# A change to a kernel

A Trainium2 kernel in Tile. Each change is traced through the code before it is run; then its result is given, and at the end why.

## The inputs

The reference program's inputs, by name, type and shape:

~~~text
x: float32 [1, 128, 256]
ctx_768: float32 [1, 12544, 192]
L0_xattn_Wq: float32 [256, 256]
L0_xattn_bq: float32 [256]
L0_xattn_Wk: float32 [192, 256]
L0_xattn_bk: float32 [256]
L0_xattn_Wv: float32 [192, 256]
L0_xattn_bv: float32 [256]
L0_xattn_W1: float32 [256, 512]
L0_xattn_b1: float32 [512]
L0_xattn_W2: float32 [512, 256]
L0_xattn_b2: float32 [256]
L0_attn_c_attn_w: float32 [256, 768]
L0_attn_c_attn_b: float32 [768]
L0_attn_c_proj_w: float32 [256, 256]
L0_attn_c_proj_b: float32 [256]
L0_ffn_Wg: float32 [256, 8]
L0_ffn_bg: float32 [8]
L0_ffn_W1: float32 [8, 256, 1024]
L0_ffn_b1: float32 [8, 1024]
L0_ffn_W2: float32 [8, 1024, 256]
L0_ffn_b2: float32 [8, 256]
L1_xattn_Wq: float32 [256, 1024]
L1_xattn_Wk: float32 [192, 1024]
L1_xattn_Wv: float32 [192, 1024]
L1_xattn_Wo: float32 [1024, 256]
L1_xattn_bo: float32 [256]
L1_attn_W: float32 [256, 256]
L1_ffn_router_kernel_DE: float32 [256, 8]
L1_ffn_kernel_gating_EDF: float32 [8, 256, 512]
L1_ffn_kernel_up_EDF: float32 [8, 256, 512]
L1_ffn_kernel_down_EFD: float32 [8, 512, 256]
~~~

## The kernel

This version passes the check below. Parts that the changes do not touch are left out, as marked.

~~~python
from contextlib import ExitStack, contextmanager
import concourse.bass as bass
import concourse.tile as tile
from concourse import mybir
from concourse.masks import make_identity
from concourse._compat import with_exitstack
F32 = mybir.dt.float32
AF = mybir.ActivationFunctionType
ALU = mybir.AluOpType
AX = mybir.AxisListType
P = 128
D = 256
C = 192
SK = 12544
NH = 16
NE = 8
KB = 512
SB = 1024
# ... lines 19 to 25 left out
def perceiver(ctx: ExitStack, tc: tile.TileContext, a: dict, out: bass.AP):
    nc = tc.nc
    const = ctx.enter_context(tc.tile_pool(name="const", bufs=1))
    ring = ctx.enter_context(tc.tile_pool(name="ring", bufs=RING))
    xp = ctx.enter_context(tc.tile_pool(name="xp", bufs=2))
    small = ctx.enter_context(tc.tile_pool(name="small", bufs=4))
    banks = {}
    @contextmanager
    def psum_pool(name, w):
        with tc.tile_pool(name=name, bufs=2, space=bass.MemoryType.PSUM) as pool:
            banks["pool"], banks["w"] = pool, w
            yield pool
    def ps_s(name):
        return banks["pool"].tile([P, 2, KB], F32, tag="s", name=name)
    def ps_w(name):
        return banks["pool"].tile([P, KB], F32, tag="w", name=name, bufs=banks["w"])
    def slot(name):
        return ring.tile([P, 2 * KB], F32, tag="p", name=name)
    def slot_weight(name, ap):
        k, n = ap.shape
# ... lines 46 to 48 left out
    ps_wide, ps_t, ps_mm = ps_s, ps_w, ps_w
    def weight(pool, name, ap, tag=None):
        k, n = ap.shape
# ... lines 52 to 54 left out
    def context_weight(pool, name, ap):
        n = ap.shape[1]
        lo = pool.tile([P, n], F32, tag=name + "_lo", name=name + "_lo")
        hi = pool.tile([P, n], F32, tag=name + "_hi", name=name + "_hi")
        nc.sync.dma_start(lo, ap[0:P, :])
        nc.sync.dma_start(hi[0:64, :], ap[P:C, :])
        nc.sync.dma_start(hi[64:P, :], ap[P:C, :])
        return lo, hi
# ... lines 63 to 77 left out
    for u in range(2):
        nc.vector.tensor_reduce(
            parity[:, u : u + 1], headmask.rearrange("p (i u) -> p u i", u=2)[:, u, :], AX.X, ALU.add
# ... lines 81 to 94 left out
    def add_row(ps, off, n, start=False, rows=rows):
        nc.tensor.matmul(ps, ones[0:1, :], rows[0:1, off : off + n], start=start, stop=True)
# ... lines 97 to 99 left out
    def layernorm(x, name, bank=None):
# ... lines 101 to 106 left out
        if bank is None:
            table(AF.Exp, name + "_table")
# ... lines 109 to 112 left out
        return xn, transposed(xp, xn, 2, name + "T", tag="xnT", bank=bank)
    def transposed(pool, t, n, name, tag, bank=None, **kw):
        tT = pool.tile([P, n, P], F32, tag=tag, name=name, **kw)
        for g in range(0, n, 4):
            m = min(4, n - g)
            pt = ps_t(f"{name}_ps{g}") if bank is None else bank
# ... lines 119 to 122 left out
    def residual(x, ps, name):
        y = xp.tile([P, D], F32, tag="x", name=name)
        nc.vector.tensor_tensor(y, ps, x, ALU.add)
        return y
    def normalised(pool, acc, hd, name):
# ... lines 128 to 130 left out
        nc.vector.tensor_tensor(
            o, acc[:, :, 0:hd], rden.unsqueeze(2).to_broadcast([P, NH, hd]), ALU.mult
        )
        return o.rearrange("p h d -> p (h d)")
    NS = (SK + SB - 1) // SB
    def load_context(pool, name, s, bufs, queue=None, place=None):
        k0 = s * SB
        n = min(SB, SK - k0)
        h = n // 2
        if place is None:
            lo = pool.tile([P, SB], F32, tag="ctx_lo", name=name + "_lo", bufs=bufs)
            hi = pool.tile([P, SB // 2], F32, tag="ctx_hi", name=name + "_hi", bufs=bufs)
        else:
            lo, hi = place(name + "_lo"), place(name + "_hi")
        queue = queue or nc.sync
        queue.dma_start(lo[:, :n], a["ctxT"][0:P, k0 : k0 + n])
        for r in range(2):
            queue.dma_start(
# ... lines 149 to 166 stand in the diff
        def tiled():
            for kc in range(h // P):
                ks = slice(kc * P, (kc + 1) * P)
# ... lines 170 to 183 stand in the diff
        m = src.shape[1]
        for i in range(m):
            nc.tensor.transpose(pt[:, i * P : (i + 1) * P], src[:, i, :], ident)
        return pt[:, : m * P].rearrange("p (m q) -> p m q", q=P)
    def spread_column(dst, col):
        nc.tensor.transpose(dst, col.to_broadcast([P, P]), ident)
    def evacuated(i, dst, src):
        if i:
            nc.scalar.copy(dst, src)
        else:
            nc.vector.tensor_copy(dst, src)
    def router(logits, name, then=None):
        nmax = small.tile([P, 1], F32, tag="r_nmax", name=name + "_nmax")
        nc.vector.tensor_reduce(nmax, logits, AX.X, ALU.max, negate=True)
        pr = small.tile([P, NE], F32, tag="r_e", name=name + "_e")
        nc.scalar.activation(pr, logits, AF.Exp, bias=nmax)
        tot = small.tile([P, 1], F32, tag="r_tot", name=name + "_tot")
        nc.vector.tensor_reduce(tot, pr, AX.X, ALU.add)
        rtot = small.tile([P, 1], F32, tag="r_rtot", name=name + "_rtot")
        nc.vector.reciprocal(rtot, tot)
        if then is not None:
# ... lines 205 to 208 left out
        for i in range(2):
            m = small.tile([P, 1], F32, tag=f"r_m{i}", name=f"{name}_m{i}")
            nc.vector.tensor_reduce(m, prob, AX.X, ALU.max)
            at = small.tile([P, NE], F32, tag=f"r_at{i}", name=f"{name}_at{i}")
            nc.vector.scalar_tensor_tensor(at, prob, m, rank, ALU.is_equal, ALU.mult)
            first = small.tile([P, 1], F32, tag=f"r_first{i}", name=f"{name}_first{i}")
            nc.vector.tensor_reduce(first, at, AX.X, ALU.max)
            oh = small.tile([P, NE], F32, tag=f"r_oh{i}", name=f"{name}_oh{i}")
            nc.vector.tensor_scalar(oh, at, first, None, ALU.is_equal)
            best.append((m, oh))
            if i == 0:
                rest = small.tile([P, NE], F32, tag="r_rest", name=name + "_rest")
                nc.vector.scalar_tensor_tensor(rest, oh, -2.0, prob, ALU.mult, ALU.add)
                prob = rest
        return best
    def combined(best, ws, scale, name):
# ... lines 225 to 227 left out
        nc.vector.scalar_tensor_tensor(w2, best[1][1], ws[1], w, ALU.mult, ALU.add)
# ... lines 229 to 231 left out
    with tc.tile_pool(name="l0w", bufs=1) as lw:
# ... lines 233 to 238 left out
        with tc.tile_pool(name="l0x", bufs=1) as work, ExitStack() as ps0:
            pp = ps0.enter_context(psum_pool("ps0", 2))
            AHEAD, LAG = 4, 13
            NV = 5
            sbs = [(j, s) for j in range(2) for s in range(NS)]
            groups = [(m, g) for m, (j, s) in enumerate(sbs) for g in range(min(SB, SK - s * SB) // 256)]
            per_octet = len(groups) // 2
            first = [t % per_octet % 10 == 0 for t in range(len(groups))]
            last = [t + 1 == len(groups) or first[t + 1] for t in range(len(groups))]
            range_of, start_of = [], []
            for t in range(len(groups)):
                if first[t]:
                    start_of.append(t)
                range_of.append(len(start_of) - 1)
            last_of = [t for t in range(len(groups)) if last[t]]
            kTs, ps, mx, spreads, kept, os, deferred = {}, {}, {}, {}, {}, {}, {}
# ... lines 255 to 265 left out
            def queries(j, xnT, pq):
# ... lines 267 to 271 left out
                nc.vector.tensor_scalar(
                    qT, pq[:, :P], cols[:, COL_BQ + j : COL_BQ + j + 1], 0.25, ALU.add, ALU.mult
# ... lines 274 to 276 left out
            def bank_m(name):
                return pp.tile([P, KB], F32, tag="m", name=name, bufs=1)
            def bank_o(name):
                return pp.tile([P, KB], F32, tag="o", name=name, bufs=1)
# ... lines 281 to 284 left out
            def pieces(t):
# ... lines 286 to 289 left out
                if g == 0:
                    ctxs[m] = load_context(work, f"x0_ctx{m}", s, 2, None if m else nc.scalar)
                    kTs[m] = work.tile([P, SB], F32, tag="kT", name=f"x0_kT{m}", bufs=3)
                lo, hi, h = ctxs[m]
# ... lines 294 to 296 left out
                filling = t < LAG - 1 + AHEAD
                def keys_out(r, src):
                    dst = kTs[m][:, r * h : (r + 1) * h]
                    if filling:
                        nc.scalar.activation(dst, src[:, :h], AF.Identity, bias=bias)
                    else:
                        nc.vector.tensor_scalar(dst, src[:, :h], bias, None, ALU.add)
# ... lines 304 to 307 left out
                def first_half(kind, make, w, evacuate):
                    bank = spare if kind == "v" and m < 2 else None
                    unit = make(f"x0_{kind}{m}", w, ctxs[m], j, bank)
                    tiled, whole, out = work_of[kind]
                    tiled.append(unit[1])
                    whole.append(lambda: unit[2](0))
                    out.append(lambda: evacuate(0, unit[0][0]))
                    deferred[m, kind] = lambda: unit[2](1), lambda: evacuate(1, unit[0][1])
                def second_half(kind):
                    for part, f in zip(work_of[kind][1:], deferred.pop((m, kind))):
                        part.append(f)
                short = s == NS - 1
                if g == 0:
                    first_half("k", project_keys, xwk, keys_out)
                if g == 1 or short:
                    second_half("k")
                if g == 2 or short:
                    first_half("v", project_values, xwv, values_out)
# ... lines 326 to 328 left out
            def scores(t):
                m, g = groups[t]
                st = [ps_s(f"x0_s{t}_{k}") for k in range(2)]
                for c in range(2):
                    ks = slice((2 * g + c) * P, (2 * g + c + 1) * P)
                    for i in range(4):
                        rs = slice(32 * i, 32 * i + 32)
                        nc.tensor.matmul(
                            st[i // 2][:, i % 2, 256 * c : 256 * c + 256], kTs[m][rs, ks],
                            qz[rs, sbs[m][0]].rearrange("p u q -> p (u q)"), start=True, stop=True,
                        )
                return st
            def keep(t, st):
                b = range_of[t]
                ps[t] = [slot(f"x0_p{t}_{k}") for k in range(2)]
                if t == start_of[b] + 1:
                    mx[b] = work.tile([P, 2, 2, KB], F32, tag="mx", name=f"x0_mx{b}")
                for k in range(2):
                    nc.scalar.copy(ps[t][k], st[k].rearrange("p a n -> p (a n)"))
                    if first[t]:
                        continue
                    m = mx[b][:, 1 - k]
                    old = ps[t - 1][1 - k].rearrange("p (a n) -> p a n", a=2) if t == start_of[b] + 1 else m
                    if b:
                        nc.vector.tensor_tensor(m, st[1 - k], old, ALU.max)
                if b == 0 and not first[t]:
                    for k in range(2):
                        m = mx[b][:, k]
                        new, old = (ps[i][k].rearrange("p (a n) -> p a n", a=2) for i in (t, t - 1))
                        nc.vector.tensor_tensor(m, new, old if t == 1 else m, ALU.max)
            def fold(b):
                spreads[b] = work.tile([P, 4, 256], F32, tag="spread", name=f"x0_spread{b}", bufs=2)
                for k in (1, 0):
                    dst, m = spreads[b][:, 2 * k : 2 * k + 2], mx[b][:, k].rearrange("p a (c n) -> p a c n", c=2)
                    if last_of[b] - start_of[b] < 9:
                        nc.vector.tensor_reduce(dst, m.rearrange("p a c n -> p a n c"), AX.X, ALU.max)
                    else:
                        nc.vector.tensor_tensor(dst, m[:, :, 0], m[:, :, 1], ALU.max)
# ... lines 367 to 395 left out
            def shift(engine, t, k, banks, by):
                if banks.stop > banks.start:
                    v = ps[t][k].rearrange("p (a c n) -> p a c n", a=2, c=2)[:, banks]
                    n = banks.stop - banks.start
                    engine.tensor_tensor(v, v, by[:, banks].unsqueeze(2).to_broadcast([P, n, 2, 256]), ALU.add)
# ... lines 401 to 406 left out
            def exponent(t, k):
                nc.scalar.activation(ps[t][k], ps[t][k], AF.Exp)
            def attend(t):
                m, g = groups[t]
                b = range_of[t]
                if first[t]:
                    os[b] = bank_o(f"x0_o{b}")
                p = ps.pop(t)
                v = vs[m % NV]
                for c in range(2):
                    for u in range(2):
                        for i in range(4):
                            n0 = KB * (i % 2) + 256 * c + P * u
                            nc.tensor.matmul(
                                os[b][32 * i : 32 * i + 32, u * P : (u + 1) * P],
                                v[:, 2 * g + c, 17 * (2 * i + u) : 17 * (2 * i + u) + 32],
                                p[i // 2][:, n0 : n0 + P],
                                start=(first[t] and c == 0 and u == 0), stop=(last[t] and c == 1),
                                skip_group_check=True,
                            )
# ... lines 427 to 452 left out
            with tc.manual_schedule():
                tiled, whole, k_out = pieces(0)
# ... lines 455 to 457 left out
                _, xnT = layernorm(x, "ln0", early[:, 0])
# ... lines 459 to 462 left out
                for t in range(len(groups) + LAG + 1):
# ... lines 464 to 469 left out
                    spread = range_spread(b) if b is not None else None
# ... lines 471 to 485 left out
                    ahead = [f for n in behind(t) for f in pieces(n)]
# ... lines 487 to 512 left out
            with tc.manual_schedule():
                xw1 = slot_weight("xw1", a["L0_xattn_W1"])
                xw2 = slot_weight("xw2", a["L0_xattn_W2"])
                pb = ps_mm("bvb_ps")
# ... lines 517 to 521 left out
                firstk, pairs = {}, {}
                def load_pair(n):
                    hi = slot(f"k0_hi{n}")
                    for s in range(n, min(n + 2, NS)):
                        k0, h = s * SB, min(SB, SK - s * SB) // 2
                        lo = slot(f"k0_lo{s}")
# ... lines 528 to 534 left out
                def first_keys():
                    for s in range(NS):
                        h = pairs[s][2]
                        pk, tiled, whole = project_keys(f"k0_{s}", kw, pairs[s], 0)
# ... lines 539 to 592 left out
                _, xnT = layernorm(x, "ln1")
        def expert_weights(e):
            return (
                [slot_weight(f"f0_w1_{e}_{c}", a["L0_ffn_W1"][e, c * P : (c + 1) * P]) for c in range(2)],
                [slot_weight(f"f0_w2_{e}_{c}", a["L0_ffn_W2"][e, c * 512 : (c + 1) * 512]) for c in range(2)],
            )
        experts = {}
        with tc.tile_pool(name="l0a", bufs=1) as work, tc.manual_schedule():
# ... lines 601 to 605 left out
            for j in (0, 2, 1, 3):
# ... lines 607 to 612 left out
                if j < 2:
                    qT = work.tile([P, P], F32, tag="qT", name=f"a0_qT{j}", bufs=2)
                    nc.vector.tensor_scalar(qT, pq[:, :P], b, 0.25, ALU.add, ALU.mult)
# ... lines 616 to 619 left out
            pv = ps_mm("a0_pv")
            for c in range(2):
                nc.tensor.matmul(pv[:, :D], xnT[:, c, :], caw[c][:, 0, 2 * D : 3 * D], start=(c == 0), stop=False)
            add_row(pv[:, :D], ROW_AV, D)
# ... lines 624 to 628 left out
            for g in range(2):
                for u in range(2):
                    for i in range(4):
                        rs = slice(32 * i, 32 * i + 32)
                        nc.tensor.matmul(
                            st[i // 2][:, i % 2, 2 * g + u, :], qz[rs, g, u, :], kT[rs, g, :], start=True, stop=True
                        )
            ps = []
            fill(1)
            for k in range(2):
                sm = work.tile([P, 8, P], F32, tag="sm", name=f"a0_sm{k}", bufs=2)
                nc.vector.tensor_tensor(
                    sm, st[k].rearrange("p a b n -> p (a b) n"), causal.unsqueeze(1).to_broadcast([P, 8, P]), ALU.add
# ... lines 642 to 644 left out
                p = work.tile([P, 8, P], F32, tag="ap", name=f"a0_p{k}", bufs=2)
                for e in range(8):
                    nc.scalar.activation(p[:, e], sm[:, e], AF.Exp, bias=nmax[:, e : e + 1])
                ps.append(p)
# ... lines 649 to 651 left out
            nc.vector.tensor_copy(v[:, :, 0:16], pv[:, :D].rearrange("p (h d) -> p h d", d=16))
            fill(4)
            load_pair(8)
            for g in range(2):
                pT = transposed(
                    work, ps[g].rearrange("p e n -> p (e n)"), 8, f"a0_pT{g}", tag="apT", bufs=2
# ... lines 658 to 679 left out
    lw = ctx.enter_context(tc.tile_pool(name="l1w", bufs=1))
# ... lines 681 to 685 left out
    with tc.tile_pool(name="l0f", bufs=2) as work, tc.manual_schedule():
        experts[2] = expert_weights(2)
        _, xnT = layernorm(x, "ln2")
# ... lines 689 to 702 left out
        def between(e, st):
            hb = work.tile([P, 8, P], F32, tag="hb", name=f"f0_hb{e}")
            b1 = cols[:, COL_B1 + 8 * e : COL_B1 + 8 * e + 8]
            nc.vector.tensor_tensor(hb, st, b1.unsqueeze(2).to_broadcast([P, 8, P]), ALU.add)
# ... lines 707 to 718 left out
        nc.vector.tensor_scalar(den, best[0][0], best[1][0], 1e-6, ALU.add, ALU.add)
# ... lines 720 to 722 left out
        hT = between(0, st)
        for e in range(NE):
            if e + 1 < NE:
                st = up(e + 1)
                nextT = between(e + 1, st)
# ... lines 728 to 735 left out
            if e == 0:
                pb = ps_mm("f0_pb")
                nc.tensor.matmul(pb[:, :D], weT, b2, start=True, stop=True)
                x = residual(x, pb[:, :D], "x3_b")
            if e + 3 < NE:
                experts[e + 3] = expert_weights(e + 3)
            elif e == NE - 1:
# ... lines 743 to 745 left out
            nc.vector.scalar_tensor_tensor(y, py[:, :D], we[:, e : e + 1], x, ALU.mult, ALU.add)
            x = y
            hT = nextT
    with tc.tile_pool(name="l1x", bufs=1) as work:
        ywk = context_weight(work, "ywk", a["L1_xattn_Wk"])
        ywv = context_weight(work, "ywv", a["L1_xattn_Wv"])
        PASSES, LAG = NH // 2, NS + 1
        periods = [(j, s) for j in range(PASSES) for s in range(NS)]
        NP = len(periods)
        ctxs, kTs, vs, ps, mx, sums, spreads, os = {}, {}, {}, {}, {}, {}, {}, {}
        folded, negm, final, ywo = {}, {}, {}, []
        qT = work.tile([P, 8, P], F32, name="x1_qT")
        with tc.manual_schedule():
            ywq = [slot_weight(f"ywq{c}", a["L1_xattn_Wq"][c * P : (c + 1) * P]) for c in range(2)]
            fill(2)
            _, xnT = layernorm(x, "ln3")
            fill(1)
            def queries(j0, j1):
                pq = ps_mm(f"x1_pq{j0}")
                for j in range(j0, j1):
                    for c in range(2):
                        nc.tensor.matmul(
                            pq[:, (j - j0) * P : (j - j0 + 1) * P], ywq[c][:, 0, j * P : (j + 1) * P],
                            xnT[:, c, :], start=(c == 0), stop=(c == 1),
                        )
                nc.vector.tensor_scalar(
                    qT[:, j0:j1, :].rearrange("p j n -> p (j n)"), pq[:, : (j1 - j0) * P], 0.125, None, ALU.mult
                )
            queries(0, 1)
        oT = work.tile([P, 8, P], F32, name="x1_oT")
        def tiles_of(s):
            n = min(SB, SK - s * SB) // P
            return [(0, 4), (4, 4)] if n == 8 else [(0, n)]
# ... lines 779 to 790 stand in the diff
                    nc.scalar.copy(dst, pk[r][:, :h])
# ... lines 792 to 803 stand in the diff
                )
            return tiled, whole, out
        def scores(t):
            j, s = periods[t]
            sts = []
            for i, (c0, n) in enumerate(tiles_of(s)):
                st = ps_s(f"x1_s{t}_{i}")
                for c in range(n):
                    ks = slice((c0 + c) * P, (c0 + c + 1) * P)
                    for u in range(2):
                        rs = slice(64 * u, 64 * u + 64)
                        nc.tensor.matmul(
                            st[:, u, c * P : (c + 1) * P], kTs[t][rs, ks], qT[rs, j, :], start=True, stop=True
                        )
                sts.append(st[:, :, : n * P])
# ... lines 819 to 825 stand in the diff
                mx[j] = work.tile([P, 2, KB], F32, tag="mx", name=f"x1_mx{j}")
            def copy(i):
                nc.scalar.copy(scores_kept(ps[t][i], sts[i].shape[2] // P), sts[i])
            def maximum(i):
                n = sts[i].shape[2] // P
                if s == 0 and i == 0:
# ... lines 832 to 846 stand in the diff
                between()
            if len(sts) == 2:
                maximum(1)
                copy(1)
            maximum(0)
        def fold(j):
            folded[j] = work.tile([P, 2, P], F32, tag="folded", name=f"x1_folded{j}")
            nc.vector.tensor_reduce(folded[j], mx[j].rearrange("p a (c q) -> p a q c", q=P), AX.X, ALU.max)
        def pass_maximum(j):
            pt = turned(ps_w(f"x1_mt{j}"), folded[j])
            negm[j] = small.tile([P, 2], F32, tag="negm", name=f"x1_negm{j}")
            nc.vector.tensor_reduce(negm[j], pt, AX.X, ALU.max, negate=True)
        def pass_spread(j):
            spreads[j] = work.tile([P, 2, P], F32, tag="spread", name=f"x1_spread{j}", bufs=2)
            if j == PASSES - 1:
# ... lines 862 to 885 stand in the diff
            o = final["both"][:, 0] if whole else ps_w(f"x1_o{t}")
            total = sum(n for c0, n in tiles_of(s))
            for p, (c0, n) in zip(ps[t], tiles_of(s)):
                for c in range(n):
                    for u in range(2):
                        us = slice(64 * u, 64 * u + 64)
                        n0 = KB * u + c * P
                        nc.tensor.matmul(
                            o[us, 0:P], vs[t][:, c0 + c, us], p[:, n0 : n0 + P],
                            start=(c0 + c == 0 and (s == 0 or not whole)),
                            stop=(c0 + c == total - 1 and (s == NS - 1 or not whole)), skip_group_check=True,
                        )
            return o
# ... lines 899 to 905 stand in the diff
                total = final["sums"]
                if s == NS - 1:
                    return
                if s == 0 and i == 0:
                    nc.vector.tensor_copy(total, scores_kept(p, n))
                    return
                if (s, i) == (NS - 2, len(tiles) - 1):
                    sums[j] = work.tile([P, 2, KB], F32, tag="wide", name="x1_allsums")
                nc.vector.tensor_tensor(sums.get(j, total), scores_kept(p, n), total, ALU.add)
                return
            v = p.rearrange("p (a c q) -> p a q c", a=2, q=P)[:, :, :, :n]
            part = work.tile([P, 2, P], F32, tag="part", name=f"x1_part{t}_{i}", bufs=3)
            nc.vector.tensor_reduce(part, v, AX.X, ALU.add)
            if s == 0 and i == 0:
                sums[j] = part
                return
            total = work.tile([P, 2, P], F32, tag="sums", name=f"x1_sums{t}_{i}", bufs=2)
            nc.gpsimd.tensor_tensor(total, sums[j], part, ALU.add)
            sums[j] = total
        def attended(t, o):
            j, s = periods[t]
            if j == PASSES - 1:
                return
            if s == 0:
                os[j] = work.tile([P, P], F32, tag="o", name=f"x1_oacc{j}", bufs=2)
                nc.vector.tensor_copy(os[j], o[:, 0:P])
            else:
                nc.vector.tensor_tensor(os[j], o[:, 0:P], os[j], ALU.add)
        def pass_end(j):
            pd = ps_w(f"x1_den{j}")
            parts = [(sums[j], c) for c in range(sums[j].shape[2] // P)]
            if j == PASSES - 1:
                n = tiles_of(NS - 1)[0][1]
                parts += [(scores_kept(ps[NP - 1][0], n), c) for c in range(n)]
            for i, (part, c) in enumerate(parts):
                for u in range(2):
                    nc.tensor.matmul(
                        pd[64 * u : 64 * u + 64, 0:P], ones[:, 0:64], part[:, u, c * P : (c + 1) * P],
                        start=(i == 0), stop=(i == len(parts) - 1), skip_group_check=True,
                    )
            if j < PASSES - 1:
                nc.vector.reciprocal(pd[:, 0:P], pd[:, 0:P])
                nc.vector.tensor_tensor(oT[:, j, :], os[j], pd[:, 0:P], ALU.mult)
            else:
                os[j] = work.tile([P, P], F32, tag="o", name=f"x1_rden{j}", bufs=2)
                nc.vector.reciprocal(os[j], pd[:, 0:P])
        def projected(j0, j1):
            for j in range(j0, j1):
# ... lines 954 to 961 stand in the diff
                if before == NP - 1:
                    pass_end(PASSES - 1)
                o = attend(before) if 0 <= before else None
                if 0 < t <= NP and periods[t - 1][1] == NS - 1:
                    pass_spread(periods[t - 1][0])
                if t == NP + 1:
                    context(t)
                    ywo.extend(
                        slot_weight(f"ywo{i}", a["L1_xattn_Wo"][512 * i : 512 * i + 512]) for i in range(2)
                    )
                if t == NP + 3:
                    for c in range(2):
                        nc.tensor.matmul(
                            final["both"][:, 1, D : 2 * D], ones, awT[:, c, :], start=(c == 0), stop=(c == 1)
                        )
                    projected(0, PASSES - 1)
                if t != NP + 1 and (NS <= t + 1 < NP or 0 <= e + 1 < NP):
                    context(t)
                k = keys(t + 1) if NS <= t + 1 < NP else None
                if t < NS:
                    kTs[t] = firstk[t]
                v = values(e + 1) if 0 <= e + 1 < NP else None
                sts = scores(t) if live else None
# ... lines 985 to 988 left out
                if 0 <= e < NP and periods[e][1] == 0:
                    shifted(e)
                if 0 <= e + 1 < NP and periods[e + 1][1]:
                    shifted(e + 1)
                late = 0 <= e < NP and periods[e][1] < 2
                if 0 <= e < NP and not late:
                    exponents(e)
                    if e == NP - 1:
                        table(AF.Sqrt, "ln4_table0")
                if o is not None:
                    added(before, 0)
                    if not end:
                        added(before, 1)
                    attended(before, o)
                short = k and v and periods[t + 1][1] == NS - 1
# ... lines 1004 to 1011 left out
                if live:
                    keep(t, sts, evicted if short else None)
                if t < NS:
# ... lines 1015 to 1017 left out
                if end:
                    fold(periods[t][0])
                if late:
                    exponents(e)
                if short:
                    k[2](0)
                elif k and v:
# ... lines 1025 to 1028 left out
                final_v = v and t == NP - 1
# ... lines 1030 to 1033 left out
                if end:
                    pass_maximum(periods[t][0])
                if o is not None:
                    if end:
                        added(before, 1)
                    del ps[before]
# ... lines 1040 to 1044 left out
                if 0 < before and periods[before - 1][1] == NS - 1:
                    pass_end(periods[before - 1][0])
            nc.vector.tensor_tensor(oT[:, PASSES - 1, :], final["both"][:, 0, 0:P], os[PASSES - 1], ALU.mult)
            projected(PASSES - 1, PASSES)
            py = final["both"][:, 1]
            add_row(py[:, :D], ROW_BO, D)
            x = residual(x, py[:, :D], "x4")
            wsum = final["both"][:, 1, D : 2 * D]
    with tc.tile_pool(name="l1a", bufs=1) as work, tc.manual_schedule():
        xn, xnT = layernorm(x, "ln4")
        ps = ps_mm("a1_ps")
        for c in range(2):
            nc.tensor.matmul(ps[:, :P], xnT[:, c, :], xnT[:, c, :], start=(c == 0), stop=(c == 1))
        nmax = small.tile([P, 1], F32, tag="s_nmax", name="a1_nmax")
        nc.vector.tensor_reduce(nmax, ps[:, :P], AX.X, ALU.max, negate=True)
# ... lines 1060 to 1062 left out
        nc.scalar.activation(ex, ps[:, :P], AF.Exp, bias=nb, scale=1.0 / 16.0)
        table(AF.Sqrt, "ln5_table0")
        tot = small.tile([P, 1], F32, tag="s_tot", name="a1_tot")
        nc.vector.tensor_reduce(tot, ex, AX.X, ALU.add)
# ... lines 1067 to 1073 left out
        nc.vector.tensor_reduce(vs, vac, AX.X, ALU.add)
# ... lines 1075 to 1077 left out
        nc.vector.tensor_reduce(ss, sp, AX.X, ALU.add)
        ss1 = small.tile([P, 1], F32, tag="s_ss1", name="a1_ss1")
        nc.vector.tensor_scalar(ss1, ss, 1e-9, None, ALU.add)
        rs = small.tile([P, 1], F32, tag="s_rs", name="a1_rs")
        nc.vector.reciprocal(rs, ss1)
        spn = work.tile([P, P], F32, name="a1_spn")
        nc.vector.tensor_scalar(spn, sp, rs, None, ALU.mult)
# ... lines 1085 to 1091 left out
        nc.vector.scalar_tensor_tensor(y, wsum, vs1, x, ALU.mult, ALU.add)
        x = y
    with tc.tile_pool(name="l1f", bufs=2) as work, tc.manual_schedule():
        _, xnT = layernorm(x, "ln5")
# ... lines 1096 to 1125 left out
        nc.scalar.activation(e2, dif, AF.Exp)
        table(AF.Silu, "f1_table")
        den = small.tile([P, 1], F32, tag="den", name="f1_den")
        nc.vector.tensor_scalar(den, e2, 1.0, None, ALU.add)
# ... lines 1130 to 1133 left out
        for e in range(NE):
# ... lines 1135 to 1143 left out
            nc.vector.scalar_tensor_tensor(y, py[:, :D], we[:, e : e + 1], x, ALU.mult, ALU.add)
# ... lines 1145 to 1189 left out
~~~

## The check

Each version is built for the chip and then run in the instruction-level simulator with its race detector on. The run must end, and the outputs must be finite and agree with the reference within bounds. A version can fail by a data race, a semaphore race, a deadlock, NaN or inf, wrong values, a read of memory that it has not written, or a refusal by the build. The simulator fills memory that was never written with NaN and refuses most reads of bytes that still belong to an earlier tile. Tile gives a tile its slot at its first write; tiles of one tag take their slots in the order in which the code first writes them, while other ready work may be reordered; a deadlock over slots is found when the kernel is built.

## Change 1, to the kernel above

~~~diff
--- before.py
+++ after.py
@@ -149,18 +149,18 @@
                 hi[64 * r : 64 * r + 64, :h], a["ctxT"][P:C, k0 + r * h : k0 + (r + 1) * h]
             )
         return lo, hi, h
-    def project_keys(name, wk, cx, j, bank=None):
+    def project_keys(name, wk, cx, j, bank=None, ahead=True):
         lo, hi, h = cx
         ps = [(bank or ps_w)(f"{name}_{r}") for r in range(2)]
         js = slice(j * P, (j + 1) * P)
         def tiled():
             for r in range(2):
                 rs = slice(64 * r, 64 * r + 64)
-                nc.tensor.matmul(ps[r][:, :h], wk[1][rs, js], hi[rs, :h], start=True, stop=False)
+                nc.tensor.matmul(ps[r][:, :h], wk[1][rs, js], hi[rs, :h], start=ahead, stop=not ahead)
         def whole(r):
-            nc.tensor.matmul(ps[r][:, :h], wk[0][:, js], lo[:, r * h : (r + 1) * h], start=False, stop=True)
+            nc.tensor.matmul(ps[r][:, :h], wk[0][:, js], lo[:, r * h : (r + 1) * h], start=not ahead, stop=ahead)
         return ps, tiled, whole
-    def project_values(name, wv, cx, j, bank=None):
+    def project_values(name, wv, cx, j, bank=None, ahead=True):
         lo, hi, h = cx
         ps = [(bank or ps_w)(f"{name}_{r}") for r in range(2)]
         js = slice(j * P, (j + 1) * P)
@@ -170,14 +170,14 @@
                 for r in range(2):
                     rs = slice(64 * r, 64 * r + 64)
                     nc.tensor.matmul(
-                        ps[r][:, ks], hi[rs, ks], wv[1][rs, js], start=(kc == 0), stop=False,
+                        ps[r][:, ks], hi[rs, ks], wv[1][rs, js], start=(ahead and kc == 0), stop=not ahead,
                         skip_group_check=True,
                     )
         def whole(r):
             for kc in range(h // P):
                 nc.tensor.matmul(
                     ps[r][:, kc * P : (kc + 1) * P], lo[:, r * h + kc * P : r * h + (kc + 1) * P],
-                    wv[0][:, js], start=False, stop=True, skip_group_check=True,
+                    wv[0][:, js], start=(not ahead and kc == 0), stop=ahead, skip_group_check=True,
                 )
         return ps, tiled, whole
     def turned(pt, src):
@@ -779,12 +779,12 @@
         def context(t):
             place = slot if t >= NP and (t - NP) % 3 == 2 else None
             ctxs[t] = load_context(work, f"x1_ctx{t}", (t + 1) % NS, 2, place=place)
-        def keys(t):
+        def keys(t, ahead=True):
             j, s = periods[t]
             kTs[t] = work.tile([P, SB], F32, tag="kT", name=f"x1_kT{t}", bufs=2)
             cx = ctxs[t - 1]
             h = cx[2]
-            pk, tiled, whole = project_keys(f"x1_k{t}", ywk, cx, j)
+            pk, tiled, whole = project_keys(f"x1_k{t}", ywk, cx, j, ahead=ahead)
             def out(r):
                 dst = kTs[t][:, r * h : (r + 1) * h]
                 if r:
@@ -792,12 +792,12 @@
                 else:
                     nc.vector.tensor_copy(dst, pk[r][:, :h])
             return tiled, whole, out
-        def values(t):
+        def values(t, ahead=True):
             j, s = periods[t]
             vs[t] = work.tile([P, 8, P], F32, tag="v", name=f"x1_v{t}", bufs=3)
             cx = ctxs[t + LAG - 2]
             n = cx[2] // P
-            pv, tiled, whole = project_values(f"x1_v{t}", ywv, cx, j)
+            pv, tiled, whole = project_values(f"x1_v{t}", ywv, cx, j, ahead=ahead)
             def out(r):
                 nc.scalar.copy(
                     vs[t][:, r * n : (r + 1) * n, :].rearrange("p k d -> p (k d)"), pv[r][:, : n * P]
@@ -819,7 +819,7 @@
             return sts
         def scores_kept(p, n):
             return p.rearrange("p (a n) -> p a n", a=2)[:, :, : n * P]
-        def keep(t, sts, between=None):
+        def keeping(t, sts):
             j, s = periods[t]
             ps[t] = [slot(f"x1_p{t}_{i}") for i in range(len(sts))]
             if s == 0:
@@ -832,15 +832,19 @@
                     return
                 old = scores_kept(ps[t][0], 4) if s == 0 else mx[j][:, :, : n * P]
                 nc.vector.tensor_tensor(mx[j][:, :, : n * P], sts[i], old, ALU.max)
-            if j == 0:
-                for i in range(len(sts)):
-                    copy(i)
-                for i in range(len(sts)):
-                    if s or i:
-                        n = sts[i].shape[2] // P
-                        m = mx[j][:, :, : n * P]
-                        old = scores_kept(ps[t][0], 4) if s == 0 else m
-                        nc.vector.tensor_tensor(m, scores_kept(ps[t][i], n), old, ALU.max)
+            def first_maximum(i):
+                if s or i:
+                    n = sts[i].shape[2] // P
+                    m = mx[j][:, :, : n * P]
+                    old = scores_kept(ps[t][0], 4) if s == 0 else m
+                    nc.vector.tensor_tensor(m, scores_kept(ps[t][i], n), old, ALU.max)
+            return copy, maximum if j else first_maximum
+        def keep(t, sts, between=None):
+            copy, maximum = keeping(t, sts)
+            if periods[t][0] == 0:
+                for f in (copy, maximum):
+                    for i in range(len(sts)):
+                        f(i)
                 return
             copy(0)
             if between is not None:
@@ -862,24 +866,38 @@
                 final["sums"] = ps_s("x1_sums")
                 final["both"] = ps_s("x1_both")
             pb = ps_w(f"x1_mb{j}")
-            if j == PASSES - 1:
-                final["spread"] = pb
+            final["spread"] = pb
             for u in range(2):
                 spread_column(pb[:, u * P : (u + 1) * P], negm[j][:, u : u + 1])
             nc.scalar.copy(spreads[j].rearrange("p u q -> p (u q)"), pb[:, : 2 * P])
+        done = set()
+        def once(*what):
+            new = what not in done
+            done.add(what)
+            return new
+        def shift(t, i, beside=False):
+            j, s = periods[t]
+            tiles = tiles_of(s)
+            if i >= len(tiles) or not once("shift", t, i):
+                return
+            n = tiles[i][1]
+            v = ps[t][i].rearrange("p (a c q) -> p a c q", a=2, q=P)[:, :, :n, :]
+            engine, by = nc.gpsimd, spreads[j]
+            if beside:
+                engine, by = nc.vector, final["spread"][:, : 2 * P].rearrange("p (u q) -> p u q", q=P)
+            engine.tensor_tensor(v, v, by.unsqueeze(2).to_broadcast([P, 2, n, P]), ALU.add)
         def shifted(t):
             j, s = periods[t]
-            for i, (p, (c0, n)) in enumerate(zip(ps[t], tiles_of(s))):
-                v = p.rearrange("p (a c q) -> p a c q", a=2, q=P)[:, :, :n, :]
-                engine, by = nc.gpsimd, spreads[j]
-                if j == PASSES - 1 and (i == 0 or s == 0):
-                    engine, by = nc.vector, final["spread"][:, : 2 * P].rearrange("p (u q) -> p u q", q=P)
-                engine.tensor_tensor(v, v, by.unsqueeze(2).to_broadcast([P, 2, n, P]), ALU.add)
+            for i in range(2):
+                shift(t, i, j == PASSES - 1 and (i == 0 or s == 0))
+        def exponent(t, i):
+            tiles = tiles_of(periods[t][1])
+            if i < len(tiles) and once("exponent", t, i):
+                v = scores_kept(ps[t][i], tiles[i][1])
+                nc.scalar.activation(v, v, AF.Exp)
         def exponents(t):
-            j, s = periods[t]
-            for p, (c0, n) in zip(ps[t], tiles_of(s)):
-                v = scores_kept(p, n)
-                nc.scalar.activation(v, v, AF.Exp)
+            for i in range(2):
+                exponent(t, i)
         def attend(t):
             j, s = periods[t]
             whole = j == PASSES - 1
@@ -899,7 +917,7 @@
         def added(t, i):
             j, s = periods[t]
             tiles = tiles_of(s)
-            if i >= len(tiles):
+            if i >= len(tiles) or not once("added", t, i):
                 return
             p, n = ps[t][i], tiles[i][1]
             if j == PASSES - 1:
@@ -954,8 +972,158 @@
                 nc.tensor.matmul(
                     final["both"][:, 1, :D], oT[:, j, :], ywo[j // 4][:, j % 4, :], start=(j == 0), stop=False
                 )
+        through = []
+        rest = []
+        def two_periods(t):
+            at = periods[t][1]
+            ends, ends_later, begins = at == NS - 1, at == NS - 2, at == 0
+            b = [t - LAG, t + 1 - LAG]
+            nx = [u + 2 for u in b]
+            j = periods[t][0] - begins
+            def first_part():
+                os_ = []
+                for u in b[: 1 if begins else 2]:
+                    if u >= 0:
+                        os_.append((u, attend(u)))
+                while through:
+                    pass_end(through.pop())
+                return os_
+            def taken(os_):
+                for u, o in os_:
+                    attended(u, o)
+                    del ps[u]
+                    if periods[u][1] == NS - 1:
+                        through.append(periods[u][0])
+            os_ = first_part()
+            context(t)
+            context(t + 1)
+            if not ends and not begins:
+                for u in nx[: 1 if ends_later else 2]:
+                    shifted(u)
+            kTs[t] = kTs.get(t) or firstk[t]
+            sts = scores(t)
+            k, v = keys(t + 1), values(t + 1 - NS)
+            k[0]()
+            v[0]()
+            if not begins:
+                while rest:
+                    added(*rest.pop(0))
+            taken(os_)
+            copy, maximum = keeping(t, sts)
+            copy(0)
+            two = len(sts) == 2
+            if begins:
+                maximum(1)
+                copy(1)
+                pass_maximum(j)
+                k[1](0)
+                pass_spread(j)
+                k[1](1)
+                shift(b[1], 0, True)
+                shift(b[1], 1)
+                for u in nx:
+                    shifted(u)
+                for r in range(2):
+                    k[2](r)
+                while rest:
+                    added(*rest.pop(0))
+                exponent(b[1], 0)
+                for f in v[1:]:
+                    for r in range(2):
+                        f(r)
+                added(b[1], 0)
+                exponent(b[1], 1)
+                added(b[1], 1)
+                exponent(nx[0], 0)
+                added(nx[0], 0)
+                exponent(nx[0], 1)
+            elif ends:
+                maximum(0)
+                fold(j)
+                for r in range(2):
+                    k[1](r)
+                pass_maximum(j)
+                for r in range(2):
+                    k[2](r)
+                v[1](0)
+                pass_spread(j)
+                v[1](1)
+                for r in range(2):
+                    v[2](r)
+                shift(nx[0], 0, True)
+                shift(nx[0], 1)
+                shifted(nx[1])
+                exponents(nx[0])
+                for i in range(2):
+                    added(nx[0], i)
+            else:
+                for f in (k, v):
+                    for r in range(2):
+                        f[1](r)
+                if ends_later:
+                    k[2](1)
+                    for r in range(2):
+                        v[2](r)
+                maximum(1)
+                copy(1)
+                if ends_later:
+                    k[2](0)
+                    maximum(0)
+                    exponents(nx[0])
+                    for i in range(2):
+                        added(nx[0], i)
+                else:
+                    maximum(0)
+                    exponent(nx[0], 0)
+                    for r in range(2):
+                        k[2](r)
+                    exponent(nx[0], 1)
+                    for r in range(2):
+                        v[2](r)
+                    exponents(nx[1])
+                    for i in range(2):
+                        added(nx[0], i)
+                    added(nx[1], 0)
+            k, v = keys(t + 2, False), values(t + 2 - NS, False)
+            for f in (k, v):
+                for r in range(2):
+                    f[1](r)
+            if begins:
+                late = [(b[1], attend(b[1]))]
+            k[0]()
+            v[0]()
+            if ends:
+                exponent(nx[1], 0)
+            for r in range(2):
+                k[2](r)
+            for r in range(2):
+                v[2](r)
+            if begins:
+                taken(late)
+                added(nx[0], 1)
+            elif ends:
+                added(nx[1], 0)
+            elif not ends_later:
+                added(nx[1], 1)
+            sts = scores(t + 1)
+            copy, maximum = keeping(t + 1, sts)
+            copy(0)
+            if ends or begins:
+                exponents(nx[1])
+                rest.extend((nx[1], i) for i in range(2))
+            if len(sts) == 2:
+                maximum(1)
+                copy(1)
+            maximum(0)
+            if ends_later:
+                fold(j)
+        PAIRED = range(NS - 1, NP - 2)
         with tc.manual_schedule():
             for t in range(NP + LAG):
+                if t in PAIRED:
+                    if (t - PAIRED[0]) % 2 == 0:
+                        two_periods(t)
+                    continue
                 before, live = t - LAG, t < NP
                 e = before + 1
                 end = live and periods[t][1] == NS - 1
~~~

### Trace

1. The diff, hunk by hunk.
 - `project_keys` and `project_values` gain `ahead`. It swaps which of `tiled` and `whole` carries `start`; these are tag "w" PSUM tiles.
 - `keys` and `values` pass `ahead` on (tags "kT" and "v").
 - `keep` is split into `keeping` and `keep` (ring tag "p", tag "mx").
 - `pass_spread` sets `final["spread"]` in every pass.
 - `once`, `shift`, `exponent` and `exponents` work on the kept scores in place. `added` is guarded by `once` (tags "part", "sums").
 - `two_periods` and `PAIRED` run two periods at a time, with new orders on the compute engines.

2. Constants. NS = ceil(12544/1024) = 13, and the last s has 256 columns. PASSES = 8, NP = 104, LAG = 14. `PAIRED = range(12, 102)` gives 45 pairs, (12,13) to (100,101). t=12 has at=12 (`ends`), t=24 at=11 (`ends_later`), t=26 at=0 (`begins`), t=38 `ends` again, t=100 at=9 (plain).

3. Does `ahead=False` start each bank once? Keys: `whole(r)` starts with `start=not ahead`, then `tiled` adds with `stop`. Values: `start=(not ahead and kc == 0)` clears the bank's bits, so columns kc=1..3 find clear bits and overwrite; `tiled` then adds. The Trainium skill's PSUM page says `first_mm` clears the whole bank and that an unflagged matmul overwrites where the bit is clear. In the second half `f[1](r)` precedes `k[0]()` and `v[0]()`, and `tiled` comes first in the first half. The sums hold.

4. Context indices. At t=12 `context(12)` and `context(13)` load s=0 and s=1. `keys(13)` and `values(0)` read `ctxs[12]`; `keys(14)` and `values(1)` read `ctxs[13]`. With bufs=2, the readers of `ctxs[t-2]` are in the previous pair. At t=12 `kTs.get(12)` is None, so `firstk[12]` serves; later keys come from `keys`. This closes.

5. Is `mx` finished before `fold`? In `ends`, t=12 is pass 0 with one score tile: `copy(0)`, then `first_maximum(0)` reads the copy, then `fold`. `mx[1]` is created at `keeping(13)`, later. In `ends_later`, `fold(j)` follows the last `maximum(0)`. For s=0, `maximum(1)` reads `ps[t][0]`, written by the `copy(0)` before it. Good.

6. Is every period shifted, exponentiated and added before `attend`? A plain pair handles nx = t-12 and t-11, attended as b in the next pair. In `ends_later` only nx[0] is handled; nx[1] becomes b[1] of `begins`, which shifts it, exponentiates it and attends it late. At t=100, 88 and 89 are done; the old loop at t=102 attends 88, shifts 90, and `once` skips repeats. Nothing is omitted.

7. Tag "sums", bufs=2. In `begins`, `added(b[1],1)` takes the free slot, and `added(nx[0],0)` needs the slot of the previous pass's last total. That total is held until `pass_end` in the next pair's `first_part`. Does GpSimd block something `pass_end` needs? The gpsimd shifts of b[1] and nx stand before that add, and of GpSimd's work the TensorE attends need only those shifts. `part` (3 slots) recycles through the first add. This wait resolves across engines.

8. Tag "v", bufs=3. `begins` holds vs[t-13] until the late attend. vs[t-12] takes t-15's slot, and vs[t-11], written after the late attend, takes t-14's, read in `first_part`. No loop.

9. Tag "w". A `ps_s` tile is [P,2,512] fp32, two banks, with bufs=2: four banks. Of the eight banks on the PSUM page, at most four remain for "w", whatever the unprinted argument is.

10. `ends`, by hand (t=38). `o0` and `o1` take two slots and pk0, pk1 the other two. pv0 and pv1 wait for the DVE `attended` calls, which need nothing from later TensorE work. Then `k[1](0)`, `k[1](1)`, and `pass_maximum` needs a fifth tile. All four are held, but both key groups are complete and ScalarE's `k[2](1)` follows only `copy(0)`, so it frees pk1. The transpose proceeds, and `k[2](0)` on VectorE frees pk0 after the reduce. This resolves.

11. `begins`, by hand (t=26). `first_part` attends b[0]=12 only: `o0`. `k[0]()` loops `for r in range(2)` and writes pk0 and pk1. `v[0]()` writes pv0 and pv1; the last takes `o0`'s slot after `taken`. ctxs[26] is s=1, h=512, so all four groups are full. Now four tiles are live, and all are half-made: `whole` has run for none. Next in the code is `pass_maximum(j)`, whose `turned(ps_w(...), folded[j])` is a TensorE transpose into a fifth "w" tile.

12. Who can free a bank for it? pk0 and pk1 end with `k[2](r)`, which reads after `k[1](r)`; pv0 and pv1 end with `v[2](r)` after `v[1](r)`. On TensorE, `k[1](0)` stands directly after `pass_maximum(j)`, and `k[1](1)` after `pass_spread(j)`, which itself needs `negm` from that transpose and a further "w" tile. So the transpose waits for an evacuation, the evacuation for `k[1]`, and `k[1]` stands behind the transpose on the same engine. Unlike step 10, no complete group is left for ScalarE to drain.

13. Could reordering break the cycle? `k[1](0)` is not a first write and is ready. However, the loop is inside `tc.manual_schedule()`, whose body is not printed; its name suggests the written engine order is kept. If blocked work were bypassed, `k[1](0)` could run first and the cycle would open. The Trainium skill does not say.

14. Remaining operands. `shift(..., True)` has VectorE read one PSUM tensor and one SBUF tensor, which is legal; gpsimd shifts read `spreads[j]` in SBUF. Ring "p" needs at most 27 slots (t-13..t in `begins`), as in the old end period. RING is left out.

15. Weighing. Flags, indices and the gpsimd waits close. The one cycle found is the fifth "w" tile in `begins`, first met at t=26. It is certain if the written TensorE order holds. The forecast is a slot deadlock found at build; the remaining doubt is whether the scheduler may pass the blocked transpose.

Verdict before the run: it deadlocks (chance of passing: 32 in 100).

### Result

The version deadlocked.

~~~text
DeadlockException: Deadlock detected!
Tile x1_ctx28_lo_7542 (needed by I-7544, InstDMACopy from kernel.py::146) is waiting for a slot of tag 'ctx_lo' of pool 'l1x' (bufs=2); all of that tag's slots are held by x1_ctx26_lo_7329, x1_ctx27_lo_7334.
Tile x1_mt1_7380 (needed by I-7381, InstMatmult from kernel.py::186) is waiting for a slot of tag 'w' of pool 'ps1' (bufs=4); all of that tag's slots are held by x1_k27_0_7358, x1_k27_1_7359, x1_v14_0_7361, x1_v14_1_7362.
If the tiles on a line above must be live at the same time, raise bufs= for their tag or give some of them another tag.
  line 1354, in kernel: with tile.TileContext(nc) as tc:
~~~

## Trying a fix

Steps 11 and 12 found it: `x1_mt1` is the fifth tile of `w` (bufs=4), behind `x1_k27_0`, `x1_k27_1`, `x1_v14_0`, `x1_v14_1`; `x1_ctx28_lo` waits behind it. The late `attend(b[1])` repeats the slip before `k[0]()`. Complete and drain keys first.

~~~diff
--- before.py
+++ after.py
@@ -1016,14 +1016,14 @@
                 maximum(1)
                 copy(1)
+                for r in range(2):
+                    k[1](r)
+                k[2](1)
                 pass_maximum(j)
-                k[1](0)
                 pass_spread(j)
-                k[1](1)
                 shift(b[1], 0, True)
                 shift(b[1], 1)
                 for u in nx:
                     shifted(u)
-                for r in range(2):
-                    k[2](r)
+                k[2](0)
                 while rest:
                     added(*rest.pop(0))
@@ -1089,8 +1089,8 @@
                 for r in range(2):
                     f[1](r)
+            k[0]()
+            v[0]()
             if begins:
                 late = [(b[1], attend(b[1]))]
-            k[0]()
-            v[0]()
             if ends:
                 exponent(nx[1], 0)
~~~

ScalarE drains the second key tile before its `pass_spread` copy, so the transpose gets a slot; the spread tile can take that slot after the reduce. The late attend now follows `tiled`, so a drained key tile gives it a bank. Tags "v" and "kT" keep their counts. The GpSimd wait on "sums" ends at the next pair's `pass_end`. Unprinted RING and paths first reached after t=26 remain the risk, but their traced waits close. Chance of passing: 83 in 100.

The patched version passed the check.

The pass confirms that the patched order builds and meets the check; it was not run on a chip. The patch cures the fault for the check. It gives up placing the maximum's transpose before `k[1](0)`, the spread's transposes between the two `k[1]` calls, and the late attend before `tiled`. The paired periods remain. No run tested the moved late attend alone.

## Why change 1 failed

The deciding rule is that, under a fixed schedule, a tile must not be first written while every slot of its tag holds an unfinished group whose remaining matmuls stand later on the same engine. It comes from the code's order and the message's slot list.

In the kernel before the change, the printed loop calls `attend(before)` ahead of `keys` and `values`, and places `pass_maximum` after the block that calls `k[2]`. Lines 1025 to 1028 are left out, so it is only likely that they drain the groups there.

On a chip. The build stops while the instructions are being ordered, so no program exists and nothing reaches a chip.

The trace in hindsight. Steps 11 and 12 decided it and hold, and `bufs=4` confirms step 9's bound. Step 13's doubt is settled for this build: the blocked transpose was not bypassed. That step could only go by the name `manual_schedule()`, and step 14's ring count had no printed `RING` to meet. The trace stopped at the first cycle in `begins` and did not test the late `attend(b[1])`, which asks for a fifth "w" tile between `f[1](r)` and `k[0]()`. In the patched version that request follows `v[0]()`, so finished key groups can give up a slot.

To carry over. When a change reorders TensorE work under a fixed schedule, list at each new PSUM tile which tiles of its tag are open, and check that a slot is free or that at least one of those tiles can be finished by TensorE instructions standing before the new tile's first write and has a last reader that does not wait behind that write. Repeat this at every later tile request in the branch, not only the first.
